# A change to a kernel

A Trainium2 kernel in raw Bass. Each change is traced through the code before it is run; then its result is given, and at the end why.

## The inputs

From the reference program:

~~~python
kernel_name = 'mk_seq_preln_d1_jaxref_r4_45ac32'
~~~

The reference program's inputs, by name, type and shape:

~~~text
L0_attn_x: float32 [2, 2048, 256]
L0_attn_W_B: float32 [16, 256]
L0_attn_W_C: float32 [16, 256]
L0_attn_W_dt1: float32 [64, 256]
L0_attn_W_dt2: float32 [256, 64]
L0_attn_b_dt2: float32 [256]
L0_attn_log_A: float32 [256, 16]
L0_attn_D_skip: float32 [256]
L0_ffn_Wr: float32 [256, 8]
L0_ffn_br: float32 [8]
L0_ffn_W1: float32 [8, 256, 1024]
L0_ffn_b1: float32 [8, 1024]
L0_ffn_W2: float32 [8, 1024, 256]
L0_ffn_b2: float32 [8, 256]
~~~

## The kernel

This version passes the check below. Parts that the changes do not touch are left out, as marked.

~~~python
from contextlib import ExitStack
from itertools import accumulate
import numpy as np
import concourse.bass as bass
from concourse import mybir
F32 = mybir.dt.float32
BF16 = mybir.dt.bfloat16
U32 = mybir.dt.uint32
ALU = mybir.AluOpType
ACT = mybir.ActivationFunctionType
AX = mybir.AxisListType
P = 128
B, T, D = 2, 2048, 256
N = 16
R = 64
E, H = 8, 1024
ROWS = B * T
TC = 512
NC = T // TC
NQ = B * NC
TI = TC // P
KD = D // P
KH = H // P
ITEMS = N * KD
# ... lines 25 to 27 left out
BATCHES = ((0, 4), (4, 7), (7, 8))
NT = NQ * TI
KEPT = [m // N % NC < NC - 1 for m in range(N * NQ)]
KEPT_POOL = [0, *accumulate(k and POOLED[KD * m] for m, k in enumerate(KEPT))]
KEPT_VECTOR = [0, *accumulate(k and not POOLED[KD * m] for m, k in enumerate(KEPT))]
POOL_PAIRS = [m for m in range(N * NQ) if POOLED[KD * m]]
HALF = P // 2
BAND = 2 * (HALF + 1)
NR, NA, NH, NHC, NCS, NW, NB = 3, 4, 8, 8, 3, 4, 6
CBD = 2 * N + R
CS = 32
FULL = ROWS // P
SPLIT = (27, 29, 31, 33)
MT = FULL + len(SPLIT)
ENTRIES = FULL + 2 * len(SPLIT)
ROUND = float(3 * 2 ** 22)
SURE = -(-(BATCHES[0][1] * TC - E * (P - 1)) // P)
HEAD = 12
LOOPED = 24
LEVELS = BATCHES[0][1] * TI
CAP = ROWS // P
FAR_A, FAR_B = E * CAP, 2 * E * CAP + 1
FAR = float(ROWS)
EPS = 1e-5
SMALL = dict(ident=P, logA=KD * N, wr=KD * CS, umask=1, wcd=KD * CBD, wdt2=D, skip=D, band=HALF + 1, last=1,
             b1=E * KH, tri=P, e_less8=E, e_base=E, tok0=NT, j128=32, tile_no=ENTRIES - SURE, turned=2 * len(SPLIT), br=E)
# ... lines 54 to 56 left out
    OFF[_name] = (_at, _at + _w)
    _at += _w
SW = _at
FIRST = ("xn0", "xn1", "bcd", "brow", "dt2_0", "dt2_1", "vlast")
FIRST_BANK = (1, 0, 1, 0, 1, 0, 1)
SOON = 4
# ... lines 63 to 69 stand in the diff
        at = {1: [("cbt", q)], 3: [("xn0", q + 1), ("xn1", q + 1)], 4: [("bcd_a", q + 1)], 5: [("bcd", q + 1)],
              6: [("brow", q + 1)], 7: [("dt2_0", q + 1)], 10: [("dt2_1", q + 1), ("vlast", q + 1)], 13: [("u_a", q)],
              14: [("u01", q), ("u23", q)]}
        if q:
            at |= {8: [("xnr0", q - 1)], 9: [("xnr1", q - 1)], 11: [("routeT", q - 1)], 12: [("route", q - 1)]}
        if q == BATCHES[0][1] + 1:
            at |= {0: [("rank", BATCHES[0][1] - 1)]}
    else:
        at = {1: [("cbt", q)], 3: [("u_a", q)], 4: [("u01", q), ("u23", q)], 6: [("lists", 0)],
# ... lines 79 to 85 stand in the diff
for _hop in ([(name, 0) for name in FIRST] + [x for q in range(NQ) for _, some in sorted(hops(q).items()) for x in some if x[0] not in PARTS]
             + list(TAIL)):
    _name, _q = _hop
    HOP[_hop] = len(HOP)
    BANK[_hop] = 2 if _hop in LATE else int(_name in ODD) if len(BANK) >= len(FIRST) else FIRST_BANK[len(BANK)]
    BEFORE[_hop], _on[BANK[_hop]] = _on[BANK[_hop]], _hop
    if _name in ("dt2_0", "dt2_1"):
        READ[_hop] = ("dt", KD * _q + int(_name[-1]) + 1)
    elif _name == "route":
        READ[_hop] = ("lg", _q + 1)
    elif _name == "lists":
        READ[_hop] = ("ids", _q + 1)
    elif _name in ("spread", "shift"):
        READ[_hop] = ("spread", _q if _name == "spread" else len(BATCHES))
    elif _name == "turn":
        READ[_hop] = ("xT", 2)
    elif _name == "rank":
        READ[_hop] = ("slot", [b for _, b in BATCHES].index(_q + 1) + 1)
    else:
        _by = "freev" if _name in ("u01", "u23") else "free"
        _read[_by] += 1
        READ[_hop] = (_by, _read[_by])
def wait(eng, sem, value):
    if not (isinstance(value, int) and value <= 0):
        eng.wait_ge(sem, value)
# ... lines 111 to 122 left out
def wait_alone(eng, sem, value, met):
    value = value if isinstance(value, int) else eng.to_reg(value)
    eng.wait_ge(met, 1)
    eng.wait_ge(sem, value)
def expert_tiles(eng, step):
# ... lines 128 to 132 left out
    for t in range(LOOPED, MT):
        step(t, t % 4, t // 4)
def split(t):
    return isinstance(t, int) and t in SPLIT
def entry(t, half=0):
    if not isinstance(t, int):
        return t
    past = sum(x < t for x in SPLIT)
    return FULL + 2 * past + half if split(t) else t - past
def fetched(t):
    return entry(t, int(split(t)))
def build(nc, x, small, w1, w2, b2, out):
    with ExitStack() as ctx:
# ... lines 146 to 160 left out
        ident = col("ident")
# ... lines 162 to 169 left out
        def x_ahead(q):
            half, at = divmod((q - 1) * TI * D, E * H)
# ... lines 172 to 177 left out
        HB, HC, AT, CT = 0, NH, NH + NHC, NH + NHC + NA
# ... lines 179 to 181 left out
        RINGS = (E * KH * D - ring_at) // TC
        CbX = sb("CbX", [P, (CT + NB - RINGS) * TC])
# ... lines 184 to 201 left out
        tail = sb("tail", [P, TI * D])
# ... lines 203 to 206 left out
        hlast = [sb(f"hlast{b}", [P, ITEMS]) for b in range(B)]
# ... lines 208 to 217 left out
        rs = [sb(f"rs{i}", [P, TI]) for i in range(2)]
# ... lines 219 to 231 left out
        runs = [stx[:, 0:E * (LEVELS + 1)]] + [sb(f"run{a}", [P, E * ((b - a) * TI + 1)])[:, :]
                                               for a, b in BATCHES[1:]]
# ... lines 234 to 238 left out
        yo = [CbX[:, i * D:(i + 1) * D] for i in range(4)]
        mrow = [bcds[:, :], mag[:, 0:2 * D], mag[:, 2 * D:4 * D], Csbs[:, H:H + 2 * D]]
        b1c = [sb(f"b1c{i}", [P, KH]) for i in range(4)]
# ... lines 242 to 248 left out
        zeros = tail[:, 0:BAND]
        big = tail[:, 0:TC]
        big2 = tail[:, TC:2 * TC]
# ... lines 252 to 254 left out
        tile_cu = sb("tile_cu", [P, ENTRIES], U32)
        b1d = [sb(f"b1d{i}", [P, KH]) for i in range(len(SPLIT))]
        gsp = [sb(f"gsp{i}", [P, 1], U32) for i in range(len(SPLIT))]
        hs = xnrTs[:, :]
        w2c = row[:, :, :].rearrange("p i d -> p (i d)")
        pairs = tail[:, 256:256 + E]
        ones = tail[:, 264:264 + E]
        odd_at = tail[:, 272:272 + E + 1]
        odd_step = tail[:, 288:288 + E + 1]
        lists_in = z[1][:, HALF:HALF + E * CAP]
        farf = z[1][:, E * CAP:2 * E * CAP]
        ids = sb("ids", [P, FAR_B + 1], U32)
        most = max(b - a for a, b in BATCHES[1:]) * TI
        listed = row[:, 0, 0:E * CAP]
        counts = dts[0][:, 0:E * CAP]
        counted = sb("counted", [P, E * CAP], BF16)
# ... lines 271 to 281 stand in the diff
        bank = [WW[:, i * 512:(i + 1) * 512] for i in range(NW)]
        misc = [ps(f"misc{i}", [P, 512]) for i in range(2)]
        YY = ps("YY", [P, 1024])
        def spot(name, q):
            return (misc[0][:, :], misc[1][:, :], YY[:, 512:1024])[BANK[name, q]]
        def unit(m):
# ... lines 288 to 290 left out
        scratch = misc[1][:, 288:512]
        hps = [WW[:, 0:1024], WW[:, 1024:2048]]
        xTps = YY[:, 0:D]
        yps = misc
# ... lines 295 to 298 left out
        s_b2 = sem("b2_loaded")
# ... lines 300 to 306 left out
        s_pconst = sem("gpsimd_constants_built")
# ... lines 308 to 341 left out
        s_rt = sem("routing_steps")
        s_oh = sem("onehot_ready")
        s_slot = sem("slots_ready")
# ... lines 345 to 351 left out
        s_ids = sem("lists_turned_kept")
# ... lines 353 to 361 left out
        s_gsp = sem("split_indices_ready")
# ... lines 363 to 367 left out
        s_yp = sem("output_product")
        s_yb = sem("residual_with_bias")
        s_yo = sem("output_ready")
# ... lines 371 to 374 left out
        def wait_read(eng, name, q):
            which, count = READ[name, q]
            eng.wait_ge(read_by[which], count)
        @block.sync
        def _(eng):
# ... lines 380 to 391 left out
            def spread_C(m):
# ... lines 393 to 395 left out
                if m >= NB:
                    wait(eng, s_hc, vector_before(last_use(m - NB) + 1))
                    wait(eng, s_Cs, pool_before(last_use(m - NB) + 1))
# ... lines 399 to 430 left out
            def load_lists():
                eng.wait_ge(s_scat, 16 * TI * BATCHES[0][1])
# ... lines 433 to 437 left out
            def refill_rings():
                end = ITEMS * NQ
                for g in range(end - 2 * NHC, end + 4):
                    if g == end - 2:
                        eng.wait_ge(s_wv, end)
                        eng.dma_start(b2_sb[:, 0:band_at], b2[:, 0:band_at]).then_inc(s_b2, 16)
# ... lines 444 to 446 left out
                    if g < end and place(g)[2]:
                        c = place(g)[0] * N + place(g)[1]
                        if c + NB >= N * NQ and CT + c % NB < RINGS:
                            wait(eng, s_hc, vector_before(g + 1))
                            wait(eng, s_Cs, pool_before(g + 1))
# ... lines 452 to 462 left out
            eng.dma_start(b2_sb[:, band_at:], b2[:, band_at:]).then_inc(s_b2, 16)
# ... lines 464 to 471 left out
        def _(eng):
            eng.memset(ones_bf[:, :], 1.0).then_inc(s_pconst, 1)
            eng.memset(zeros, 0.0).then_inc(s_pconst, 1)
            eng.memset(mhalf[:, :], -0.5).then_inc(s_pconst, 1)
            eng.memset(eps[:, :], EPS).then_inc(s_pconst, 1)
            eng.memset(zero[:, :], 0.0).then_inc(s_pconst, 1)
            eng.memset(row[:, 0, 0:KD * P], 0.0).then_inc(s_pconst, 1)
            eng.memset(cbrow[:, :, :], 0.0).then_inc(s_pconst, 1)
            eng.memset(z[1][:, :], FAR).then_inc(s_far, 1)
            eng.wait_ge(s_pconst, 7)
            eng.memset(cbrow[:, :, N:N + 1], 1.0).then_inc(s_pconst, 1)
            eng.wait_ge(s_pconst, 8)
            own = {"n": 0}
            def rstd(which, count):
                eng.wait_ge(s_var[which], count)
                wait(eng, (s_xn, s_xn2)[which], count - 1)
# ... lines 488 to 523 left out
            def make_band(pair):
                q, p = divmod(pair, N // 2)
                wait_read(eng, "brow", q)
                wait(eng, s_wv, 4 * (pair - NR + 1))
                eng.tensor_tensor(bands[pair % NR].rearrange("p i (t s) -> p i t s", s=2),
                                  col("band").unsqueeze(1).unsqueeze(3).to_broadcast([P, TI, HALF + 1, 2]),
                                  brow[q % B][:, :, N + 2 * p:N + 2 * p + 2].unsqueeze(2)
                                  .to_broadcast([P, TI, HALF + 1, 2]), ALU.mult).then_inc(s_R, 1)
            def keep_h(m):
# ... lines 533 to 535 left out
                eng.tensor_tensor(hlast[q % B][:, h * N + n:h * N + n + 2], last_of_pair(m),
                                  vlast[q % B][:, h * N + n:h * N + n + 2], ALU.subtract).then_inc(s_hl, 1)
            def make_hc(g):
# ... lines 539 to 541 left out
                wait(eng, s_y, g - NHC + 1)
                eng.tensor_tensor(hc[g % NHC], hb_of(g), Csb[i % NCS][:, :], ALU.mult).then_inc(s_hcp, 1)
            def enlist(tiles):
                wait_alone(eng, s_slot, 1, s_pconst)
                for k in tiles:
                    eng.indirect_dma_start(
                        out=lists, out_offset=bass.IndirectOffsetOnAxis(ap=slotu[:, k:k + 1], axis=0),
                        in_=col("tok0", k, k + 1), in_offset=None).then_inc(s_scat, 16)
            def emit(q):
                b, first, last = q % B, q == 0, q == NQ - 1
                for n in range(N):
# ... lines 553 to 577 left out
                    if last and n in (8, 10, 13):
                        t = (8, 10, 13).index(n)
                        gather(t, t, 0)
                        b1_copy(t, t)
            def gather(t, u, r):
                if isinstance(t, int) and t in (0, SURE):
                    eng.wait_ge(s_ids, 1 if t == 0 else 2)
                    eng.wait_ge(s_store, 16 * (BATCHES[0][1] if t == 0 else NQ))
# ... lines 586 to 596 stand in the diff
                    out=mrow[u], out_offset=None, in_=token_rows[0:listed, :],
                    in_offset=bass.IndirectOffsetOnAxis(ap=index[:, :], axis=0),
                    bounds_check=listed - 1, oob_is_err=False).then_inc(s_row[u], 16)
            def b1_copy(t, u):
                wait(eng, s_g, t - 3)
                if split(t):
                    e = eng.value_load(tile_eu[0:1, bass.ds(entry(t, 1), 1)], min_val=0, max_val=E - 1)
                    eng.tensor_copy(b1d[SPLIT.index(t)][:, :], sm[:, bass.ds(e * KH + OFF["b1"][0], KH)])
                e = eng.value_load(tile_eu[0:1, bass.ds(entry(t), 1)], min_val=0, max_val=E - 1)
                eng.tensor_copy(b1c[u][:, :], sm[:, bass.ds(e * KH + OFF["b1"][0], KH)]).then_inc(s_b1, 1)
            def put(t, u):
                wait_alone(eng, s_yo, t + 1, s_pconst)
                eng.indirect_dma_start(
                    out=outrows, out_offset=bass.IndirectOffsetOnAxis(ap=ocol[u][:, :], axis=0),
# ... lines 611 to 613 left out
            eng.tensor_tensor(sg0[:, :], ve[0][:, :], rs[0][:, :], ALU.mult).then_inc(s_sg, 1)
            for pair in range(2):
                make_band(pair)
            row_products(0, 0)
            start_ahead(1, 1, SOON + 1)
            for q in range(NQ):
                emit(q)
            if pooled(ITEMS * NQ - 1):
# ... lines 622 to 632 stand in the diff
                eng.wait_ge(s_out[u], 16 * ((MT - u + 3) // 4))
        @block.scalar
        def _(eng):
            eng.preload_act_table_set("natural_log_exp_and_others")
            eng.wait_ge(s_small, 16)
            eng.activation(negA[:, :], col("logA"), ACT.Exp).then_inc(s_Ae, 1)
            def evac(name, q):
# ... lines 640 to 643 left out
                elif name == "bcd":
                    wait(eng, s_crow, 16 * q)
                    eng.activation(bcd[0:CBD, :], source[0:CBD, :], ACT.Copy).then_inc(s_free, 1)
                elif name == "brow":
                    eng.activation(brow[b], source[:, 0:TI * 2 * N].rearrange("p (i n) -> p i n", n=2 * N),
                                   ACT.Copy).then_inc(s_free, 1)
                elif name in ("dt2_0", "dt2_1"):
                    h = int(name[-1])
                    eng.activation(mag[:, h * TC:(h + 1) * TC], source[:, :], ACT.Abs).then_inc(s_pab, 1)
                elif name == "vlast":
                    eng.activation(vlast[b][:, :], source[:, 0:KD * N], ACT.Copy).then_inc(s_free, 1)
                elif name == "cbt":
                    eng.activation(cbt, source[:, 0:P], ACT.Copy).then_inc(s_free, 1)
                elif name == "routeT":
                    eng.activation(routed, source[:, 0:P], ACT.Copy).then_inc(s_free, 1)
                elif name in ("xnr0", "xnr1"):
                    eng.activation(xnrT[int(name[-1])], source[:, :], ACT.Copy).then_inc(s_free, 1)
            def soft_exp(q, h):
                part = slice(h * TC, (h + 1) * TC)
                eng.wait_ge(s_pab, KD * q + h + 1)
                eng.activation(mag[:, part], mag[:, part], ACT.Exp, scale=-1.0).then_inc(s_pms, 1)
            def soft_log(q, h):
                part = slice(h * TC, (h + 1) * TC)
                eng.wait_ge(s_pms, KD * q + h + 1)
                eng.activation(mag[:, part], mag[:, part], ACT.Ln, bias=1.0).then_inc(s_pm, 1)
            def norm1(q, tiles, rs, nm):
                for i in tiles:
                    ins = eng.activation(xin[q % B][:, i, :], xin[q % B][:, i, :], ACT.Identity,
                                         scale=rs[:, i:i + 1], bias=nm[:, i:i + 1])
                if TI - 1 in tiles:
                    ins.then_inc(s_xn, 1)
            def norm2(q, tiles):
                if 0 in tiles:
                    eng.wait_ge(s_rs[1], q + 1)
                for i in tiles:
                    ins = eng.activation(row[:, i, 0:D], row[:, i, D:2 * D], ACT.Identity,
                                         scale=rs[1][:, i:i + 1], bias=nm[1][:, i:i + 1])
                if TI - 1 in tiles:
                    ins.then_inc(s_xn2, 1)
            def copy_C(g):
# ... lines 684 to 686 left out
                wait(eng, s_hcp, i - NCS + 1)
                eng.activation(Csb[i % NCS][:, :], Cb[m % NB], ACT.Copy, scale=invA[:, h * N + n:h * N + n + 1])\
                   .then_inc(s_Cs, 1)
            def exp_a(g):
# ... lines 691 to 695 left out
                wait(eng, s_h, g - NA + 1)
# ... lines 697 to 726 left out
            def copy_first_W1():
                eng.wait_ge(s_ids, 1)
# ... lines 729 to 731 left out
                for h in range(KD):
                    ins = eng.activation(w1c[0][h], w1_sb[:, h, bass.ds(e * H, H)], ACT.Copy)
                ins.then_inc(s_w1c0, 1)
# ... lines 735 to 753 left out
            def gelus(t, u):
                eng.wait_ge(s_b1, t + 1)
                wait(eng, s_yp, t - 1)
                if split(t):
                    for c in range(2):
                        eng.wait_ge(s_hh, 2 * SPLIT.index(t) + c + 1)
# ... lines 760 to 784 left out
        def _(eng):
# ... lines 786 to 789 left out
            def fill(name, q):
                b = q % B
                if name == "u_a":
# ... lines 793 to 797 left out
                    for k in range(2):
                        mm = u_product(k, q)
                    mm.then_inc(s_ua, 1)
# ... lines 801 to 807 left out
                if name in ("xn0", "xn1"):
# ... lines 809 to 812 left out
                    for i in range(TI):
                        mm = eng.transpose(to[:, i * P:(i + 1) * P], xin[b][:, i, h * P:(h + 1) * P], ident)
                elif name in ("bcd_a", "bcd"):
                    h = int(name == "bcd")
                    wait_read(eng, f"xn{h}", q)
                    mm = eng.matmul(to[0:CBD, :], col("wcd", h * CBD, (h + 1) * CBD), xnT[h],
# ... lines 819 to 821 left out
                elif name == "brow":
                    wait_read(eng, "bcd", q)
                    for i in range(TI):
                        mm = eng.transpose(to[:, i * 2 * N:(i + 1) * 2 * N], bcd[0:2 * N, i * P:(i + 1) * P],
                                           ident[0:2 * N, 0:2 * N])
                elif name in ("dt2_0", "dt2_1"):
                    h = int(name[-1])
                    wait_read(eng, "bcd", q)
                    mm = eng.matmul(to[:, :], col("wdt2", h * P, (h + 1) * P)[0:CBD + 1, :], bcd[:, :], start=True,
                                    stop=True)
                elif name == "vlast":
                    eng.wait_ge(s_cb, 2 * q + 2)
                    for h in range(KD):
                        mm = eng.matmul(to[:, h * N:(h + 1) * N], xin[b][:, TI - 1, h * P:(h + 1) * P], blast[:, :],
                                        start=True, stop=True)
                elif name == "cbt":
                    eng.wait_ge(s_cb, 2 * q + 1)
                    mm = eng.transpose(to[:, 0:P], cbrow[:, :, :].rearrange("p i n -> p (i n)"), ident)
                elif name in ("u01", "u23"):
                    eng.wait_ge(s_ua, q + 1)
                    mm = u_product(2 + int(name == "u23"), q)
                elif name in ("xnr0", "xnr1"):
                    h = int(name[-1])
                    eng.wait_ge(s_xn2, q + 1)
                    for i in range(TI):
                        mm = eng.transpose(to[:, i * P:(i + 1) * P], row[:, i, h * P:(h + 1) * P], ident)
                elif name == "route":
                    wait_read(eng, "routeT", q)
                    mm = eng.transpose(to[:, 0:P], routed, ident)
                elif name == "routeT":
                    wait_read(eng, "xnr1", q)
                    for h in range(KD):
                        for i in range(TI):
                            mm = eng.matmul(to[CS * i:CS * (i + 1), 0:P], col("wr", h * CS, (h + 1) * CS),
                                            xnrT[h][:, i * P:(i + 1) * P], start=(h == 0), stop=(h == KD - 1))
                elif name == "rank":
                    batch = READ[name, q][1] - 1
# ... lines 859 to 861 left out
                    eng.wait_ge(s_oh, batch + 1)
                    eng.matmul(to[:, 0:tiles * E], tri_bf[:, :], chosen, start=True, stop=True)
                    mm = eng.matmul(totals[:, 1:, :], ones_bf[:, :], onehot[:, 0:tiles, :], start=True, stop=True)
                elif name == "lists":
                    eng.wait_ge(s_lists, 16 * (q + 1))
                    for i in range(E * CAP // P):
                        mm = eng.transpose(to[:, i * P:(i + 1) * P], lists_in[:, i * P:(i + 1) * P], ident)
                elif name == "spread":
                    tiles = (BATCHES[q][1] - BATCHES[q][0]) * TI
                    done = (BATCHES[q][0] - BATCHES[1][0]) * TI
                    for j in range(tiles):
                        eng.wait_ge(s_mark, done + j + 1)
                        for part in range(2):
                            mm = eng.matmul(to[:, 0:E * CAP], mark_p[j][:, part, :], mark_c[j],
                                            start=(j == 0 and part == 0), stop=(j == tiles - 1 and part == 1))
                elif name == "shift":
                    wait_read(eng, "spread", 2)
                    mm = eng.matmul(to[HALF:P, 0:E * CAP], ident[0:HALF, 0:HALF], listed[0:HALF, :],
                                    start=True, stop=True)
                elif name == "turn":
                    for t in range(2):
                        eng.wait_ge(s_row[t], 16)
                        for h in range(KD):
                            mm = eng.transpose(to[:, t * D + h * P:t * D + (h + 1) * P], mrow[t][:, h * P:(h + 1) * P],
                                               ident)
                mm.then_inc(s_full, 1)
            def make_w(m, part):
# ... lines 889 to 892 left out
                def product(r, k, at=0, width=BAND, start=False):
                    rows = slice(HALF * r, HALF * r + HALF)
# ... lines 895 to 897 left out
                if part == 0:
# ... lines 899 to 909 left out
                    product(1, 1, at=2 * HALF, width=2).then_inc(s_wf, 1)
                else:
# ... lines 912 to 915 left out
                    product(1, 1, width=2 * HALF).then_inc(s_wv, 2)
            def add_y(g):
# ... lines 918 to 927 left out
                if j == 0:
                    wait(eng, s_z, 2 * q)
                for i in range(TI):
                    at = i * D + h * P
                    mm = eng.matmul(YY[:, at:at + P], hc[g % NHC][:, i * P:(i + 1) * P], ident, is_transpose=True,
                                    start=(j == 0 and i % 2 == 0), stop=(j == ITEMS - 1), skip_group_check=True)
                mm.then_inc(s_y, 1)
            def emit(q):
                at = hops(q)
                for n in range(N):
                    m = N * q + n
                    for hop in at.get(n, ()):
                        fill(*hop)
# ... lines 941 to 948 left out
            eng.wait_ge(s_pconst, 2)
# ... lines 950 to 956 left out
            for name in FIRST[:-1]:
                if name == "bcd":
                    fill("bcd_a", 0)
                fill(name, 0)
                if name == "xn1":
                    eng.wait_ge(s_const, 2)
                    for h in range(KD):
                        mm = eng.transpose(YY[:, h * P:(h + 1) * P], invA4[:, h].rearrange("p k n -> p (k n)"), ident)
                    mm.then_inc(s_skip, 1)
            for part in range(2):
                for m in range(2):
                    make_w(m, part)
            fill(FIRST[-1], 0)
            for q in range(NQ):
                emit(q)
            def turn_x(t, u, r):
                eng.wait_ge(s_row[u], 16 * (r + 1))
                if isinstance(t, int) and t == 2:
                    eng.wait_ge(s_z, 2 * NQ)
                wait(eng, s_xT, t)
# ... lines 977 to 986 stand in the diff
                        if pooled(g):
                            eng.wait_ge(s_h, g + 1)
                        else:
                            eng.wait_ge(s_hc, vector_before(g) + 1)
                if isinstance(t, int) and t == 0:
                    eng.wait_ge(s_w1c0, 1)
# ... lines 993 to 995 left out
                wait(eng, s_g, t - 1)
                if split(t):
                    e = eng.value_load(tile_eu[0:1, bass.ds(entry(t), 1)], min_val=0, max_val=E - 1)
                    for c in range(2):
                        for h in range(KD):
                            for half, w1_cols in enumerate((w1_sb[:, h, bass.ds(e * H + c * 512, 512)],
                                                            w1c[u % 2][h][:, c * 512:(c + 1) * 512])):
                                rows = slice(HALF * half, HALF * half + HALF)
                                b = h * P + HALF * half
                                mm = eng.matmul(hps[u % 2][rows, c * 512:(c + 1) * 512], xT[u % 2][:, b:b + HALF],
                                                w1_cols, start=(h == 0), stop=(h == KD - 1), skip_group_check=True)
                        mm.then_inc(s_hh, 1)
                    return
                for j in (j for part in parts for j in range(part * KH // 2, (part + 1) * KH // 2)):
                    for h in range(KD):
                        mm = eng.matmul(hps[u % 2][:, j * P:(j + 1) * P], w1c[u % 2][h][:, j * P:(j + 1) * P],
                                        xT[u % 2][:, h * P:(h + 1) * P],
                                        start=(h == 0), stop=(h == KD - 1))
                    if j % 4 == 3:
                        mm.then_inc(s_hps, 1)
            def turn_hidden(t, u):
                for j in range(KH):
                    if j % 4 == 0:
                        eng.wait_ge(s_hs, 2 * SPLIT.index(t) + j // 4 + 1)
# ... lines 1020 to 1031 stand in the diff
                eng.wait_ge(s_g, t + 1)
                wait(eng, s_yo, t - 1)
                if split(t):
                    for j in range(KH):
                        for half, w2_cols in enumerate((w2_sb[:, bass.ds(e * KH * D + j * D, D)],
                                                        w2c[:, j * D:(j + 1) * D])):
                            rows = slice(HALF * half, HALF * half + HALF)
                            a = j * P + HALF * half
                            mm = eng.matmul(yps[u % 2][rows, 0:D], hT[u % 2][:, a:a + HALF], w2_cols,
# ... lines 1041 to 1051 stand in the diff
            def step(t, u, r):
                if not (isinstance(t, int) and (t + 1 >= MT or t in (1, 2))):
                    hidden(t + 1, (u + 1) % 4)
                if not (isinstance(t, int) and (t + 2 >= MT or t == 1)):
                    turn_x(t + 2, (u + 2) % 4, r + (u + 2) // 4)
                if isinstance(t, int) and t == 0:
                    hidden(2, 2)
                    fill(*TAIL[0])
                    turn_x(3, 3, 0)
# ... lines 1061 to 1077 stand in the diff
            expert_tiles(eng, step)
        @block.vector
        def _(eng):
            own = {"ln": 0, "rt": 0, "tab": 0}
            sems = {"ln": s_ln, "rt": s_rt, "tab": s_tab}
            def done(ins, kind):
                ins.then_inc(sems[kind], 1)
# ... lines 1085 to 1089 left out
            def aggregate(which, count):
                wait(eng, (s_xn, s_xn2)[which], count)
                wait_alone(eng, s_ln, own["ln"], s_x)
                for i in range(TI):
                    ins = eng.bn_aggr(mv[which][:, i, :], st[which][:, i * 6:(i + 1) * 6])
                ins.then_inc(s_var[which], 1)
# ... lines 1096 to 1099 left out
            def count():
# ... lines 1101 to 1106 left out
            count()
# ... lines 1108 to 1110 left out
            for i in range(2):
                ins = eng.tensor_scalar(xin[0][:, i, :], xin[0][:, i, :], rs[0][:, i:i + 1], nm[0][:, i:i + 1], ALU.mult,
                                        ALU.add)
            ins.then_inc(s_xnv, 1)
# ... lines 1115 to 1120 left out
            eng.wait_ge(s_pconst, 6)
# ... lines 1122 to 1143 left out
            def keep_h(g):
# ... lines 1145 to 1147 left out
                eng.tensor_tensor(hlast[q % B][:, h * N + n:h * N + n + 2], unit(g // 2)[:, 1022:1024],
                                  vlast[q % B][:, h * N + n:h * N + n + 2], ALU.subtract).then_inc(s_hlv, 1)
            def make_hc(g):
# ... lines 1151 to 1154 left out
                wait(eng, s_y, g - NHC + 1)
                eng.scalar_tensor_tensor(hc[g % NHC], w_of(g), invA[:, h * N + n:h * N + n + 1],
                                         Cb[m % NB], ALU.mult, ALU.mult).then_inc(s_hc, 1)
            def dt_add(q, h):
                eng.wait_ge(s_pm, KD * q + h + 1)
                part = slice(h * TC, (h + 1) * TC)
                eng.scalar_tensor_tensor(dts[q % B][:, part], spot(f"dt2_{h}", q)[:, :], 0.0, mag[:, part], ALU.max,
# ... lines 1162 to 1166 left out
            def u_times_x(q, which):
                name = ("u01", "u23")[which]
                eng.wait_ge(s_full, HOP["u23", q] + 1)
                if which == 0:
                    wait(eng, s_z, 2 * q)
# ... lines 1172 to 1175 left out
                for i in range(2):
                    k = which + 2 * i
                    ins = eng.scalar_tensor_tensor(tail[:, k * D:(k + 1) * D], spot(name, q)[:, i * D:(i + 1) * D],
                                                   std_of(q, k), xin[q % B][:, k, :], ALU.add, ALU.mult)
                ins.then_inc(s_freev, 1)
            def finish_rows(q, which):
                eng.wait_ge(s_y, ITEMS * (q + 1))
                wait_read(eng, "u23", q)
                wait(eng, s_store, 16 * q)
                for k in range(2 * which, 2 * which + 2):
                    ins = eng.scalar_tensor_tensor(row[:, k, D:2 * D], YY[:, k * D:(k + 1) * D], mean_of(q, k),
                                                   tail[:, k * D:(k + 1) * D], ALU.add, ALU.add)
                ins.then_inc(s_z, 1)
# ... lines 1189 to 1192 left out
            def logits(q):
                rows, mine = spot("route", q), lg[:, q * TI:(q + 1) * TI, :]
                top = rows[:, 256:256 + TI]
                eng.wait_ge(s_full, HOP["route", q] + 1)
                done(eng.tensor_tensor(mine, rows[:, 0:P].rearrange("p (i e) -> p i e", e=CS)[:, :, 0:E],
                                       col("br").unsqueeze(1).to_broadcast([P, TI, E]), ALU.add), "rt")
                done(eng.tensor_reduce(top, mine, AX.X, ALU.max), "rt")
                eng.tensor_tensor(mine, mine, top.unsqueeze(2).to_broadcast([P, TI, E]), ALU.subtract)\
                   .then_inc(s_lg, 1)
            def choose(batch, part):
# ... lines 1203 to 1211 stand in the diff
                if part == 0:
                    wait_read(eng, *(("u01", q1), ("u01", q1), ("route", NQ - 1))[batch])
                    eng.wait_ge(s_pe, q1)
                    done(eng.tensor_reduce(top, mine, AX.X, ALU.add), "rt")
                    done(eng.reciprocal(top, top), "rt")
                elif part == 1:
                    done(eng.tensor_tensor(mine, mine, over_e(top), ALU.mult), "rt")
                    done(eng.tensor_reduce(top, mine, AX.X, ALU.max), "rt")
                elif part == 2:
                    done(eng.tensor_tensor(found, mine, over_e(top), ALU.is_equal), "rt")
                    done(eng.tensor_tensor(found, found, less8, ALU.mult), "rt")
                else:
                    done(eng.tensor_reduce(top, found, AX.X, ALU.min), "rt")
                    eng.tensor_tensor(onehot[:, 0:tiles, :], over_e(top), less8, ALU.is_equal).then_inc(s_oh, 1)
            def place_tokens(batch, parts=(0, 1)):
                q0, q1 = BATCHES[batch]
                tiles = (q1 - q0) * TI
                ranks = spot("rank", q1 - 1)
# ... lines 1230 to 1232 left out
                before = col("e_base").unsqueeze(2) if batch == 0 else run[batch - 1][:, :, (q0 - BATCHES[batch - 1][0]) * TI:(q0 - BATCHES[batch - 1][0]) * TI + 1]
                if 0 in parts:
                    eng.wait_ge(s_full, HOP["rank", q1 - 1] + 1)
# ... lines 1236 to 1239 left out
                    done(eng.tensor_tensor_scan(runs[batch], keep,
                                                ranks[:, 128:128 + (tiles + 1) * E], 0.0, ALU.mult, ALU.add), "rt")
                if 1 not in parts:
                    return
                done(eng.tensor_tensor(slot, slot, run[batch][:, :, 0:tiles].rearrange("p e i -> p i e"), ALU.add), "rt")
                done(eng.tensor_tensor(slot, slot, onehot[:, 0:tiles, :], ALU.mult), "rt")
                done(eng.tensor_reduce(slotf, slot, AX.X, ALU.add), "rt")
                if batch == 0:
# ... lines 1248 to 1254 left out
                eng.wait_ge(s_slot, batch + 1)
            def mark(batch, some):
                row_at, column = where[:, 0, :], where[:, 1, :]
                for j in some:
                    k = BATCHES[batch][0] * TI + j
# ... lines 1260 to 1265 left out
            def join(batch):
                if batch == 1:
                    eng.wait_ge(s_ids, 1)
                    eng.wait_ge(s_store, 16 * NQ)
                    wait_read(eng, "xnr1", NQ - 1)
                    done(eng.tensor_copy(listed, ids[:, 0:E * CAP]), "rt")
                else:
                    eng.wait_ge(s_spread, 1)
                eng.wait_ge(s_full, HOP["spread", batch] + 1)
                eng.tensor_tensor(listed, listed, spot("spread", batch)[:, 0:E * CAP], ALU.subtract)\
                   .then_inc(s_spread, 1)
            def first_table(step):
                part = misc[1]
# ... lines 1279 to 1307 left out
                else:
# ... lines 1309 to 1311 left out
                    eng.tensor_tensor(tile_cu[:, 0:SURE], tc, kth, ALU.add).then_inc(s_first, 1)
            def keep_ids():
                eng.wait_ge(s_full, HOP["lists", 0] + 1)
                eng.tensor_copy(ids[:, 0:E * CAP], spot("lists", 0)[:, 0:E * CAP]).then_inc(s_ids, 1)
# ... lines 1316 to 1371 left out
            def aggregate_ahead(k0, k1):
                wait_alone(eng, s_ln, own["ln"], s_x)
                for k in range(k0, k1):
                    ins = eng.bn_aggr(mvx[:, k, :], stx[:, k * 6:(k + 1) * 6])
                ins.then_inc(s_varx, 1)
# ... lines 1377 to 1379 left out
            eng.wait_ge(s_pconst, 8)
# ... lines 1381 to 1385 left out
            def copy_W1(t, u):
                wait(eng, s_hps, 2 * t - 2)
                e = eng.value_load(tile_eu[0:1, bass.ds(fetched(t), 1)], min_val=0, max_val=E - 1)
                for h in range(KD):
                    c = eng.tensor_copy(w1c[u % 2][h], w1_sb[:, h, bass.ds(e * H, H)])
                c.then_inc(s_w1c, 1)
            def copy_W2(t):
                i = SPLIT.index(t)
                if i:
                    eng.wait_ge(s_yp, SPLIT[i - 1] + 1)
                else:
                    eng.wait_ge(s_store, 16 * NQ)
                    wait_read(eng, "xnr1", NQ - 1)
                e = eng.value_load(tile_eu[0:1, bass.ds(entry(t, 1), 1)], min_val=0, max_val=E - 1)
                eng.tensor_copy(w2c, w2_sb[:, bass.ds(e * KH * D, KH * D)]).then_inc(s_w2c, 1)
            def copy_xT(t, u):
                eng.wait_ge(s_xTp, t - 1)
                wait(eng, s_hps, 2 * t - 2)
                eng.tensor_copy(xT[u % 2], xTps).then_inc(s_xT, 1)
# ... lines 1405 to 1421 left out
            def last_table():
# ... lines 1423 to 1432 left out
                done(eng.scalar_tensor_tensor(g1, cnt.unsqueeze(2).to_broadcast([P, E, 32]), float(-HALF),
# ... lines 1434 to 1451 left out
                done(eng.tensor_scalar(tile_cu[:, SURE:FULL], tc[:, 0:FULL - SURE], float(FAR_A), None, ALU.min), "tab")
                done(eng.tensor_scalar(tile_eu[:, SURE:FULL], te[:, 0:FULL - SURE], float(E - 1), None, ALU.min), "tab")
            def halves_table():
                slots = 2 * len(SPLIT)
                cnt = ntok[:, :]
                te, tc = tile_e[:, FULL - SURE:ENTRIES - SURE], tile_c[:, FULL - SURE:ENTRIES - SURE]
                over, index = tail[:, 304:305], tail[:, 312:312 + slots]
                oe, oc = tail[:, 320:320 + slots], tail[:, 328:328 + slots]
                turned = tail[:, 336:336 + slots]
# ... lines 1461 to 1470 left out
                done(eng.scalar_tensor_tensor(index, over.to_broadcast([P, slots]), -2.0, col("tile_no", 0, slots),
# ... lines 1472 to 1476 left out
                done(eng.tensor_tensor(g4, odd_at.unsqueeze(1).to_broadcast([P, slots, E + 1]),
                                       index.unsqueeze(2).to_broadcast([P, slots, E + 1]), ALU.is_le), "tab")
                done(eng.tensor_reduce(oe, g4[:, :, 1:E + 1], AX.X, ALU.add), "tab")
                done(eng.tensor_tensor(g5, g4, odd_step.unsqueeze(1).to_broadcast([P, slots, E + 1]), ALU.mult), "tab")
                done(eng.tensor_reduce(oc, g5, AX.X, ALU.add), "tab")
                done(eng.tensor_tensor(turned, g4[:, :, 0], col("turned"), ALU.mult), "tab")
                done(eng.tensor_tensor(oc, oc, turned, ALU.add), "tab")
                done(eng.scalar_tensor_tensor(tc, te, float(E), tc, ALU.is_lt, ALU.mult), "tab")
# ... lines 1485 to 1498 stand in the diff
                if split(t):
                    eng.tensor_tensor(yo[u][0:HALF, :], mrow[u][0:HALF, D:2 * D], b2_sb[0:HALF, bass.ds(e * D, D)], ALU.add)
                    e = eng.value_load(tile_eu[0:1, bass.ds(entry(t, 1), 1)], min_val=0, max_val=E - 1)
                    eng.tensor_tensor(yo[u][HALF:P, :], mrow[u][HALF:P, D:2 * D], b2_sb[HALF:P, bass.ds(e * D, D)], ALU.add)\
                       .then_inc(s_yb, 1)
# ... lines 1504 to 1514 stand in the diff
                    place_tokens(1)
                    mark(1, range(0, 6))
                    logits(NQ - 1)
# ... lines 1518 to 1544 stand in the diff
    from concourse.bass_utils import run_bass_kernel_spmd
    a = {k.removeprefix("L0_"): np.asarray(v) for k, v in inputs.items()}
    def halves(w):
        return w.reshape(KD, P, -1).transpose(1, 0, 2).reshape(P, -1)
    f = np.float32
    one = np.arange(P)
# ... lines 1551 to 1557 left out
    band = np.zeros((P, HALF + 1), f)
    band[one, one % HALF] = 1.0
    band[one, one % HALF + 1] = -1.0
    parts = dict(
        ident=np.eye(P, dtype=f), logA=halves(a["attn_log_A"]),
# ... lines 1563 to 1565 left out
        b1=a["ffn_b1"].reshape(E, KH, P).transpose(2, 0, 1).reshape(P, -1),
# ... lines 1567 to 1572 left out
        tile_no=np.tile(np.concatenate([np.arange(FULL - SURE), FULL - SURE + np.arange(2 * len(SPLIT)) // 2])
                        .astype(f), (P, 1)),
        turned=np.tile((np.arange(2 * len(SPLIT)) % 2 * (FAR_A + 1)).astype(f), (P, 1)),
        br=np.tile(a["ffn_br"], (P, 1)))
    assert list(parts) == list(SMALL)
    arrays = {
        "x_in": np.ascontiguousarray(a["attn_x"]),
        "small_in": np.ascontiguousarray(np.concatenate(list(parts.values()), axis=1)),
        "w1_in": np.ascontiguousarray(
            a["ffn_W1"].reshape(E, KD, P, H).transpose(2, 1, 0, 3).reshape(P, KD, E * H)),
        "w2_in": np.ascontiguousarray(
            a["ffn_W2"].reshape(E, KH, P, D).transpose(2, 0, 1, 3).reshape(P, E * KH * D)),
# ... lines 1585 to 1593 left out
~~~

## The check

Each version is built for the chip and then run in the instruction-level simulator with its race detector on. The run must end, and the outputs must be finite and agree with the reference within bounds. A version can fail by a data race, a semaphore race, a deadlock, NaN or inf, wrong values, a read of memory that it has not written, or a refusal by the build. The simulator fills memory that was never written with NaN and refuses most reads of bytes that still belong to an earlier tile. The race detector takes semaphore waits and drains, with what follows from them, as order. Queue order serves between TensorE's matmuls and transposes, except in the row-tile case below; on another engine it does not order a compute instruction's write after an earlier compute instruction's read, whatever the distance. It also counts as data races, when nothing orders them, two engines on one PSUM bank and 32-partition quadrant, reads included; two matmuls from different row tiles of one tiling mode into one bank and quadrant; and two Pool instructions in which different Q7 cores both read or both write the same 16 partitions, the cores being counted from each operand's start partition. A wait on an engine's compute instruction covers its earlier compute instructions. Most reads of SBUF or PSUM bytes last written under another tensor's name are refused, padding included.

## Change 1, to the kernel above

~~~diff
--- before.py
+++ after.py
@@ -63,7 +63,7 @@
 ODD = ("u01", "xn0", "bcd", "dt2_0", "dt2_1", "rank", "spread")
 PARTS = ("bcd_a", "u_a")
 UNEVACUATED = ("u01", "u23", "route", "rank", "lists", "spread", "shift", "turn") + PARTS
-LATE = (("xnr0", NQ - 1), ("xnr1", NQ - 1), ("routeT", NQ - 1), ("route", NQ - 1), ("rank", NQ - 1), ("spread", 2),
+LATE = (("xnr0", NQ - 1), ("xnr1", NQ - 1), ("routeT", NQ - 1), ("route", NQ - 1), ("spread", 1), ("rank", NQ - 1), ("spread", 2),
         ("shift", 0))
 def hops(q):
     if q + 1 < NQ:
@@ -79,7 +79,7 @@
               8: [("xnr0", q - 1)], 9: [("xnr1", q - 1)], 10: [("routeT", q - 1)], 11: [("route", q - 1)],
               13: [("turn", 0)]}
     return at
-TAIL = (("rank", BATCHES[1][1] - 1),) + LATE[:4] + (("spread", 1),) + LATE[4:]
+TAIL = (("rank", BATCHES[1][1] - 1),) + LATE
 HOP, BANK, BEFORE, READ = {}, {}, {}, {}
 _read = {"free": 0, "freev": 0}
 _on = [None, None, None]
@@ -271,11 +271,11 @@
         where = sb("where", [P, 3, most])
         lane = sb("lane", [P, 1])
         spare = sm[:, OFF["wcd"][0]:OFF["skip"][1]]
-        kept = [(spare[:, 0:P], spare[:, P:2 * P]), (spare[:, 2 * P:3 * P], spare[:, 3 * P:4 * P]),
+        kept = [(spare[:, 0:P], spare[:, P:2 * P]), (spare[:, 2 * P:3 * P], spare[:, 3 * P:4 * P]), (spare[:, 4 * P:5 * P], z[1][:, P:2 * P]),
                 (brow[0][:, :, :].rearrange("p i n -> p (i n)"), brow[1][:, :, :].rearrange("p i n -> p (i n)")),
                 (cbrow[:, :, :].rearrange("p i n -> p (i n)"), z[1][:, TC - P:TC])]
         lent = [(some[:, 2 * i * P:(2 * i + 1) * P], some[:, (2 * i + 1) * P:(2 * i + 2) * P])
-                for some in (CbX, tail) for i in range(4)]
+                for some, least in ((CbX, 1), (tail, 0)) for i in range(least, 4)]
         mark_p = [p.bitcast(BF16).rearrange("p (a c) -> p a c", c=P) for p, _ in kept + lent]
         mark_c = [c.bitcast(BF16) for _, c in kept + lent]
         WW = ps("WW", [P, NW * 512])
@@ -586,11 +586,14 @@
                 listed = BATCHES[0][1] * TC if isinstance(t, int) and t < SURE else ROWS
                 if split(t):
                     index = gsp[SPLIT.index(t)]
-                    wait_alone(eng, s_gsp, 1, s_pconst)
+                    wait_alone(eng, s_gsp, SPLIT.index(t) + 1, s_pconst)
                 else:
                     index = gcol[u]
                     c = eng.value_load(tile_cu[0:1, bass.ds(entry(t), 1)], min_val=0, max_val=FAR_A)
-                    wait(eng, s_yo, t - 3)
+                    if isinstance(t, int) and t == 4:
+                        eng.wait_ge(s_yb, 1)
+                    else:
+                        wait(eng, s_yo, t - 3)
                     eng.tensor_copy(index[:, :], ids[:, bass.ds(c, 1)]).then_inc(s_gcol, 1)
                     wait_alone(eng, s_gcol, entry(t) + 1, s_pconst)
                 eng.indirect_dma_start(
@@ -622,11 +625,13 @@
                 make_hc(ITEMS * NQ - 1)
             eng.wait_ge(s_hcp, POOL_BEFORE[-1])
             def step(t, u, r):
-                if not (isinstance(t, int) and t + 3 >= MT):
+                if not (isinstance(t, int) and (t + 3 >= MT or t == 1)):
                     gather(t + 3, (u + 3) % 4, r + (u + 3) // 4)
                     b1_copy(t + 3, (u + 3) % 4)
                 if isinstance(t, int) and t == 0:
                     rstd(1, NQ)
+                    gather(4, 0, 1)
+                    b1_copy(4, 0)
                 put(t, u)
             expert_tiles(eng, step)
             for u in range(4):
@@ -977,10 +982,6 @@
                 for h in range(KD):
                     mm = eng.transpose(xTps[:, h * P:(h + 1) * P], mrow[u][:, h * P:(h + 1) * P], ident)
                 mm.then_inc(s_xTp, 1)
-            def keep_warm(count):
-                for i in range(count):
-                    eng.matmul(misc[0][:, 256:256 + P], ident, ident, is_transpose=True, start=True, stop=True,
-                               skip_group_check=True)
             def hidden(t, u, parts=(0, 1)):
                 if isinstance(t, int) and t < 2:
                     for g in range(ITEMS * NQ - NW + 2 * t, ITEMS * NQ - NW + 2 * t + 2):
@@ -1020,12 +1021,12 @@
                     mm = eng.transpose(hps[u % 2][:, j * P:(j + 1) * P], hs[:, j * P:(j + 1) * P], ident)
                     if j % 4 == 3:
                         mm.then_inc(s_hps, 1)
-            def outputs(t, u):
+            def outputs(t, u, parts=(0, 1)):
                 if isinstance(t, int) and t == 0:
                     eng.wait_ge(s_w2a, 16 * 4)
                     eng.wait_ge(s_w2b, 16 * RINGS)
                 if isinstance(t, int) and t == 1:
-                    wait_read(eng, "spread", 1)
+                    wait_read(eng, "rank", BATCHES[1][1] - 1)
                 e = eng.value_load(tile_eu[0:1, bass.ds(entry(t), 1)], min_val=0, max_val=E - 1)
                 if split(t):
                     eng.wait_ge(s_w2c, SPLIT.index(t) + 1)
@@ -1041,11 +1042,12 @@
                                             start=(j == 0), stop=(j == KH - 1), skip_group_check=True)
                     mm.then_inc(s_yp, 1)
                     return
-                for j in range(KH):
+                for j in (j for part in parts for j in range(part * KH // 2, (part + 1) * KH // 2)):
                     mm = eng.matmul(yps[u % 2][:, 0:D], hT[u % 2][:, j * P:(j + 1) * P],
                                     w2_sb[:, bass.ds(e * KH * D + j * D, D)],
                                     start=(j == 0), stop=(j == KH - 1))
-                mm.then_inc(s_yp, 1)
+                if 1 in parts:
+                    mm.then_inc(s_yp, 1)
             hidden(0, 0)
             for g in range(ITEMS * NQ - 4, ITEMS * NQ):
                 add_y(g)
@@ -1061,17 +1063,19 @@
                     for part in range(2):
                         fill(*TAIL[1 + part])
                         hidden(3, 3, (part,))
-                    for hop in TAIL[3:5]:
-                        fill(*hop)
-                        keep_warm(6)
-                outputs(t, u)
-                if isinstance(t, int) and t == 0:
-                    fill("spread", 1)
+                    fill("routeT", NQ - 1)
+                    outputs(0, 0, (0,))
+                    fill("route", NQ - 1)
+                    outputs(0, 0, (1,))
+                else:
+                    outputs(t, u)
                 if split(t + 1):
                     turn_hidden(t + 1, (u + 1) % 4)
                 if isinstance(t, int) and t == 1:
+                    fill("spread", 1)
+                if isinstance(t, int) and t == 2:
                     fill("rank", NQ - 1)
-                if isinstance(t, int) and t == 2:
+                if isinstance(t, int) and t == 3:
                     fill("spread", 2)
                 if isinstance(t, int) and t == 4:
                     fill("shift", 0)
@@ -1203,9 +1207,8 @@
                 q0, q1 = BATCHES[batch]
                 tiles = (q1 - q0) * TI
                 mine = lg[:, q0 * TI:q1 * TI, :]
-                free = scratch if batch + 1 < len(BATCHES) else YY[:, 800:1024]
-                top = free[:, 0:tiles]
-                found = free[:, 64:64 + tiles * E].rearrange("p (i e) -> p i e", e=E)
+                top, found = (scratch[:, 0:tiles], scratch[:, 64:64 + tiles * E]) if batch + 1 < len(BATCHES) else (rs[0][:, :], hlast[1][:, :])
+                found = found.rearrange("p (i e) -> p i e", e=E)
                 less8 = col("e_less8").unsqueeze(1).to_broadcast([P, tiles, E])
                 def over_e(ap):
                     return ap.unsqueeze(2).to_broadcast([P, tiles, E])
@@ -1485,14 +1488,14 @@
                 done(eng.scalar_tensor_tensor(te, te, float(E), te, ALU.is_lt, ALU.mult), "tab")
                 done(eng.tensor_tensor(tile_cu[:, FULL:], tc, oc, ALU.add), "tab")
                 done(eng.scalar_tensor_tensor(tile_eu[:, FULL:], oe, float(E - 1), te, ALU.min, ALU.add), "tab")
-            def split_indices():
-                eng.wait_ge(s_ids, 2)
-                for i, t in enumerate(SPLIT):
-                    for half, rows in enumerate((slice(0, HALF), slice(HALF, P))):
-                        c = eng.value_load(tile_cu[0:1, bass.ds(entry(t, half), 1)], min_val=0, max_val=FAR_B)
-                        ins = eng.tensor_copy(gsp[i][rows, :], ids[rows, bass.ds(c, 1)])
+            def split_indices(i):
+                if i == 0:
+                    eng.wait_ge(s_ids, 2)
+                for half, rows in enumerate((slice(0, HALF), slice(HALF, P))):
+                    c = eng.value_load(tile_cu[0:1, bass.ds(entry(SPLIT[i], half), 1)], min_val=0, max_val=FAR_B)
+                    ins = eng.tensor_copy(gsp[i][rows, :], ids[rows, bass.ds(c, 1)])
                 ins.then_inc(s_gsp, 1)
-            def finish(t, u, r):
+            def residual(t, u, r):
                 e = eng.value_load(tile_eu[0:1, bass.ds(entry(t), 1)], min_val=0, max_val=E - 1)
                 wait(eng, s_out[u], 16 * r)
                 eng.tensor_copy(ocol[u][:, :], (gsp[SPLIT.index(t)] if split(t) else gcol[u])[:, :])
@@ -1504,11 +1507,12 @@
                 else:
                     eng.tensor_tensor(yo[u], mrow[u][:, D:2 * D], b2_sb[:, bass.ds(e * D, D)], ALU.add)\
                        .then_inc(s_yb, 1)
+            def add_outputs(t, u):
                 eng.wait_ge(s_yb, t + 1)
                 eng.wait_ge(s_yp, t + 1)
                 eng.tensor_tensor(yo[u], yo[u], yps[u % 2][:, 0:D], ALU.add).then_inc(s_yo, 1)
             def step(t, u, r):
-                if not (isinstance(t, int) and (t + 2 >= MT or t < 2)):
+                if not (isinstance(t, int) and (t + 2 >= MT or t < 3)):
                     copy_W1(t + 2, (u + 2) % 4)
                     copy_xT(t + 2, (u + 2) % 4)
                 if isinstance(t, int) and t == 0:
@@ -1518,27 +1522,33 @@
                     mark(1, range(6, 12))
                     for part in range(4):
                         choose(2, part)
+                elif isinstance(t, int) and t == 1:
+                    copy_W1(4, 0)
+                    copy_xT(4, 0)
                     join(1)
-                if isinstance(t, int) and t == 0:
-                    eng.wait_ge(s_b2, 16 * 2)
-                finish(t, u, r)
+                    residual(t, u, r)
+                else:
+                    residual(t, u, r)
+                add_outputs(t, u)
                 if split(t + 2):
                     copy_W2(t + 2)
-                if isinstance(t, int) and t == 1:
+                if isinstance(t, int) and t == 2:
                     place_tokens(2)
                     mark(2, range(TI))
-                if isinstance(t, int) and t == 2:
+                if isinstance(t, int) and t == 3:
                     last_table()
                     join(2)
-                if isinstance(t, int) and t == 3:
+                if isinstance(t, int) and t == 4:
                     halves_table()
-                if isinstance(t, int) and t == 4:
+                if isinstance(t, int) and t == 5:
                     eng.wait_ge(s_gcol, SURE)
                     eng.wait_ge(s_full, HOP["shift", 0] + 1)
                     eng.tensor_copy(ids[HALF:P, FAR_A + 1:FAR_B], spot("shift", 0)[HALF:P, 0:E * CAP])
                     eng.tensor_copy(ids[:, 0:E * CAP], listed).then_inc(s_ids, 1)
-                if isinstance(t, int) and t == 5:
-                    split_indices()
+                if isinstance(t, int) and 6 <= t < 6 + len(SPLIT):
+                    split_indices(t - 6)
+            eng.wait_ge(s_b2, 16 * 2)
+            residual(0, 0, 0)
             expert_tiles(eng, step)
 def kernel(**inputs):
     import concourse.bacc as bacc
~~~

### Trace

1. The hunks, in order:
- LATE/TAIL: `("spread", 1)` joins LATE, so its bank goes from misc[1] to bank 2 (YY[:,512:1024]). TAIL keeps its sequence rank6, xnr0, xnr1, routeT, route, spread1, rank7, spread2, shift.
- kept gains (spare[:,512:640], z[1][:,128:256]); lent loses CbX[:,0:256].
- gather: per-split wait on s_gsp; tile 4 waits `s_yb >= 1` instead of s_yo 1.
- Pool step: gather(4) and b1_copy(4) move from step 1 to step 0.
- keep_warm removed; outputs gets halves; outputs(1) waits on rank 6's reader instead of spread 1's.
- PE step: spread1, rank7 and spread2 sit after outputs(1), (2) and (3).
- choose(2) uses rs[0] and hlast[1] instead of YY[:,800:1024].
- split_indices split per tile; finish divided into residual and add_outputs.
- Vector step: tile 4's copies move to step 1, the tables go one step later, and residual(0) goes ahead of the loop.

2. Hop order. Does the PE fill in HOP order, since s_full is a count? Step 0 fills rank6, xnr0, xnr1, routeT, route. Step 1 fills spread1, step 2 rank7, step 3 spread2, step 4 shift. This equals TAIL. Bank 2's chain is route (lg 8), spread1 (spread 1), rank7 (slot 3), spread2 (spread 2), shift. The use of BEFORE inside fill is left out, but each value has a vector producer: logits(7) and choose in step 0, join(1) in step 1, place_tokens(2) in step 2, join(2) in step 3.

3. misc[1]. outputs(1) writes misc[1] in full. Its last vector use is rank 6, read by place_tokens(1). `("slot", 2)` is reached only when that function's slots are ready, and a wait covers earlier vector instructions, including choose(1) on scratch. choose(2) no longer touches PSUM scratch, so spread1 in bank 2 is not hit by it; without that move the YY bank would be shared. Closed.

4. outputs(0) in halves. Part 0 runs j=0..3 with start at j==0; part 1 runs j=4..7 and stop at 7, in misc[0]. Between them `fill("route", NQ - 1)` writes the YY bank. The Trainium skill's PSUM page says a first_mm clears the bits of its own bank only, so misc[0]'s group survives. Could needing s_g before route deadlock the scalar engine? hidden(3) has already waited `s_g, t - 1` = 2, so s_g >= 1 is met. s_yp increments only if 1 is in parts: once.

5. choose(2) operands. tiles=4, so top [P,4] equals rs[0], and found 4*8=32 equals hlast[1]'s ITEMS=32. For batch 0, 64+128=192 fits in 224. Are the old contents dead? KEPT leaves out q=3 and 7, so hlast[1] is last written at q=5 and serves q=6; rs[0] serves the first norm. Any consumer feeds `s_y`, and finish_rows(7) waits `ITEMS * (q + 1)` = 256. Step 0 is printed in full and has no finish_rows, so that wait lies ahead. Pool's later rstd(1, NQ) writes rs[1]. The exact scan lines are left out.

6. Marks. Batch 1 has 12 tiles and 5+7=12 buffers. spare is 192+256+256=704 wide, and 640 fits. Skip columns 448:512 were already reused. z[1][:,128:256] overlaps lists_in (64:320): is the PE still reading it? keep_ids waits `HOP["lists", 0] + 1`, and s_ids 1 precedes the first gather. farf starts at 256, and the other z slice at 384, so they are disjoint. j=4 gets the old j=3 pair; j=5..11 keep their buffers (CbX 1..3, tail 0..3).
Batch 2 uses kept[0..3], rewritten in step 2. join(1) waited for spread1's s_full, so the PE reads are over. last_table then runs before spread2 may have read the marks; its work buffers g1 and others are left out. The printed tables lie in tail, outside kept.

7. residual(0) ahead of the loop. It writes yo[0]=CbX[:,0:256], exactly the dropped lent pair, so no mark is lost. C-ring readers are over by s_y 256. It reads mrow[0] and gcol[0]: the turn copy waited on s_full for turn, which waited on s_row[0] 16. It reads b2_sb after `eng.wait_ge(s_b2, 16 * 2)`. Can that wait hang? The later b2 load follows s_wv and ring waits. If a store of q=7 stands before it, it needs Pool's rstd(1, NQ), and ahead of that Pool has gather(3) with s_yo 0 and b1_copy(3) with s_g 0: nothing from the vector step. No cycle appears. residual(1) writes yo[1] after join(1), hence after spread1 read CbX[:,256:512].

8. gather(4). It overwrites gcol[0] and mrow[0]. Vector's two reads precede s_yb 1. The PE's turn read precedes the vector's turn copy, and the first gather's DMA had landed. The put reads ocol[0], not gcol[0]. s_gcol wait is 5, after gathers 0..3 gave 4. s_row[0] climbs 16 to 32 with the first already consumed. b1_copy(4) waits `s_g, 1`, so b1c[0] is free. Pool step 1 skips and step 2 issues gather(5), waiting s_yo 2, which put(1) already needed.

9. Vector step 1. copy_W1(4) waits s_hps 6, given by hidden 0..2. copy_xT(4) waits s_xTp 3, from turn_x(4) in PE step 2. Before that the PE needs outputs(1) (slot 2, and s_g 2 from the scalar engine) and spread1 (12 marks, lg 8), all but s_g from vector step 0 or earlier. So no ring closes. Tile 5's copies come at step 3: step 2 is skipped, no tile missed or doubled.

10. Steps 2 to 5. rank7 needs onehot 3 (step 0). Spread2 needs marks 13..16 from step 2. Vector join(2) follows add_outputs(3), and the PE reaches spread2 after outputs(3), which needs s_yo 2. Shift needs spread 2. At t=5, `s_gcol, SURE` = 9 needs gather(8) in Pool step 5, which waits s_yo 5; the vector has given 6. gather(9) in Pool step 6 waits s_ids 2, given by that block. tile_eu[9] is written at t=3, before copy_W1(9) at step 7.

11. Split indices. t=6..9 are Python integers below HEAD=12, giving s_gsp 1..4. Pool tile 27 waits 1, 29 waits 2, 31 waits 3, 33 waits 4. halves_table ran at t=4, and s_ids 2 covers it. Residual's read of gsp[i] follows copy_xT(t), which follows Pool's wait. Closed.

12. The step structure: t==0 takes no residual, t==1 takes one after join, all others and loop trips take one in else. s_yb thus reaches t+1 at add_outputs(t). Removing keep_warm leaves no wait behind; its writes went only to misc[0][:,256:384].

13. No fault is found. The riskiest new access is gather(4) overwriting gcol[0] and mrow[0] before output 0 is finished, closed by `eng.wait_ge(s_yb, 1)` after residual's reads. The remaining doubt is the unseen table buffers beside kept[2]. The forecast is a pass.

Verdict before the run: it passes the check (chance of passing: 82 in 100).

### Result

The version passed the check.

## Why change 1 passed

A near version failed with a data race:

~~~text
PsumBankConflict: PSUM bank conflict (core 0): PE WRITE(misc1) and the earlier DVE READ(misc1) both use PSUM bank 5, partitions 0-31, and nothing orders them: the earlier instruction is DVE instruction #635 and engine PE is only synchronized with DVE instructions through #622.
[cut]
~~~

From that version to this one:

~~~diff
--- before.py
+++ after.py
@@ -1026,4 +1026,6 @@
                     eng.wait_ge(s_w2a, 16 * 4)
                     eng.wait_ge(s_w2b, 16 * RINGS)
+                if isinstance(t, int) and t == 1:
+                    wait_read(eng, "rank", BATCHES[1][1] - 1)
                 e = eng.value_load(tile_eu[0:1, bass.ds(entry(t), 1)], min_val=0, max_val=E - 1)
                 if split(t):
~~~

The delicate place is PSUM `misc[1]`. Hop `rank` of q=6 leaves its result there, and `outputs(1, ...)` then writes the same tensor, because `yps = misc`. Before the change, `wait_read(eng, "spread", 1)` stood in front of `outputs(1)`. With `("spread", 1)` in LATE, that hop lies in the YY bank and is filled only after `outputs(1)`, so the old wait could not stay.

What keeps the order is `wait_read(eng, "rank", BATCHES[1][1] - 1)`. For q=6 it gives `("slot", 2)`, and a wait on an engine's compute instruction covers its earlier compute instructions. The other semaphore waits printed in `outputs` do not help at t=1: `wait(eng, s_yo, t - 1)` has value 0 at t=1 and emits nothing, and `s_g` comes from the scalar engine, whose gelus of tile 1 wait on nothing that follows the rank reads in `place_tokens(1)`.

The near version lacks exactly this wait, with the `if` above it. Its message names a PE write of misc1 after the DVE read #635, with PE synchronized with DVE only through #622. The pair is likely a matmul of `outputs(1)` and a rank read in `place_tokens(1)`.

The deciding rule is the check's: two engines on one bank and quadrant must be ordered. The Trainium skill's PSUM page makes such an overlap a hardware error too, when the accesses coincide.

The trace in hindsight. The forecast was right. Step 3 decided it: it put rank 6's last reader in `place_tokens(1)` and closed it with `("slot", 2)`, the wait whose absence the near run shows. Step 13 ranked gather(4) as the riskiest access; no run tests its `s_yb` wait alone.

Step 6, "farf starts at 256, and the other z slice at 384, so they are disjoint": `farf` is z[1] columns 256:512 and contains 384:512. Only the new slice, 128:256, is clear of both.

Step 3, "outputs(1) writes misc[1] in full": it writes `yps[u % 2][:, 0:D]`, columns 0:256 of 512, on all partitions. The conclusion stands, because the rule goes by bank and quadrant.

Step 9 does not list the waits of join(1): besides spread1, the printed `join` waits for `s_ids` 1, `s_store` at `16 * NQ` and the reader of xnr1 of q=7. The pass shows that these are met.

Steps 5 and 6 left the scan and the tables' work buffers unseen, and step 7 supposed a store before the b2 loads; the pass settles these for the simulator. Step 9 took the copies of tiles 2 and 3 from left-out lines.

To carry over. When a hop moves to another PSUM bank or later in the order, list what the wait on its reader also protected, and check that the next writer of the old bank waits on that bank's new last reader.
